# A change to a kernel

A Trainium2 kernel in raw Bass. Each change is traced through the code before it is run; then its result is given, and at the end why.

## The inputs

From the reference program:

~~~python
kernel_name = 'mk_conv_preact_d4_conv_nchw512_r2_907f02'
~~~

The reference program's inputs, by name, type and shape:

~~~text
x: float32 [16, 256, 32, 32]
L0_conv_w: float32 [256, 256]
L0_conv_bias: float32 [256]
L1_conv_w_v: float32 [32, 32, 8]
L1_conv_w1: float32 [16, 32, 8]
L1_conv_gn_gamma: float32 [128]
L1_conv_gn_beta: float32 [128]
L1_conv_w2: float32 [18, 16]
L1_conv_b2: float32 [18]
L2_conv_dw_w: float32 [256, 1, 3, 3]
L2_conv_dw_b: float32 [256]
L2_conv_bn1_g: float32 [256]
L2_conv_bn1_b: float32 [256]
L2_conv_bn1_m: float32 [256]
L2_conv_bn1_v: float32 [256]
L2_conv_pw_w: float32 [256, 256, 1, 1]
L2_conv_pw_b: float32 [256]
L2_conv_bn2_g: float32 [256]
L2_conv_bn2_b: float32 [256]
L2_conv_bn2_m: float32 [256]
L2_conv_bn2_v: float32 [256]
L3_conv_dw_w: float32 [256, 1, 3, 3]
L3_conv_dw_b: float32 [256]
L3_conv_ln_g: float32 [256]
L3_conv_ln_b: float32 [256]
L3_conv_off_w: float32 [256, 288]
L3_conv_off_b: float32 [288]
L3_conv_mask_w: float32 [256, 144]
L3_conv_mask_b: float32 [144]
L3_conv_in_w: float32 [256, 256]
L3_conv_in_b: float32 [256]
L3_conv_out_w: float32 [256, 256]
L3_conv_out_b: float32 [256]
~~~

## The kernel

This version passes the check below. Parts that the changes do not touch are left out, as marked.

~~~python
from contextlib import ExitStack
from itertools import count
import concourse.bass as bass
import numpy as np
from concourse import mybir
F32 = mybir.dt.float32
I32 = mybir.dt.int32
ALU = mybir.AluOpType
ACT = mybir.ActivationFunctionType
AX = mybir.AxisListType
P = 128
B, C, H, W = 16, 256, 32, 32
K = C // P
N = H * W
HALF = N // 2
HR = H // 2
TILES = N // P
TR = P // W
GN_EPS, LN_EPS, BN_EPS = 1e-5, 1e-5, 1e-5
DW_THRESH, PW_THRESH = 4.0, 0.001
TAPS = 9
G = 16
CG = C // G
OM = G * 3 * TAPS
TG = TILES * G
REACH = 3
E = 2 * REACH + 1
R = REACH + 1
D = 2 * R + 1
PADW = W + 2 * R
PADH = H + 2 * R
PIXELS = PADH * PADW
JB = 4
BW = W // JB
SLOTS = BW + 2 * R
HG = JB * G
QROWS = H // 4
Q = QROWS * W
SPAN = D * BW
XROW = D * BW * SLOTS * HG
PAIR = C + CG
FOUND = P
RING = 3
SAVED = 3
POINTS = TAPS * TG
TOP = 16
UNSET = 1000
FAR = 4096
LEAD = 3
END = 1 << 30
STEP = {"gn0": -LEAD, "L0": 3}
for _name, _after, _steps in (("L1", "L0", 16), ("dyn", "L1", 9), ("L2", "dyn", 11), ("pw", "L2", 9), ("L3", "pw", 4),
                              ("ln", "L3", 11), ("om", "ln", 5), ("sparse", "om", 8), ("end", "sparse", 4)):
    STEP[_name] = STEP[_after] + _steps
UNITS = 2 * D
BUILD_AT = [STEP["gn0"] + 2.3] + [STEP["L0"] + i for i in (1, 2, 4, 6, 8, 11)] + [STEP["L1"] + 4.5, STEP["dyn"] + 0.2] \
    + [STEP["L2"] + 3.5, STEP["pw"] + 1, STEP["pw"] + 2, STEP["L3"] + 3.5, STEP["ln"], STEP["ln"] + 2, STEP["ln"] + 3,
       STEP["om"] - 0.1, STEP["om"] + 4]
SECOND_HATS_AT = STEP["dyn"] + 1
FIRST_BAND_AT = STEP["om"] + 6
SAMPLE_AT = [STEP["L1"] + 1.1, STEP["L2"] + 2, STEP["L3"] + 2, STEP["om"] + 5]
RESULT_AT = [STEP["dyn"] + 1.1, STEP["pw"], STEP["ln"] - 1, STEP["end"]]
POINTERS_AT, PLACES_AT, VALUES_AT, TURNED_AT, MIXED_AT = (STEP["L0"] + i for i in (1.5, 4.5, 8.5, 9.5, 11.5))
def weave(*streams):
    at = [next(stream, END) for stream in streams]
    while min(at) < END:
        i = at.index(min(at))
        at[i] = next(streams[i], END)
COLS = {}
_at = 0
for _name, _n in (("q_bias", K), ("dw2_b", K), ("bn1_g", K), ("bn1_b", K), ("bn1_m", K), ("bn1_v", K),
                  ("pw_b", K), ("bn2_g", K), ("bn2_b", K), ("bn2_m", K), ("bn2_v", K), ("dw3_b", K),
                  ("ln_g", K), ("ln_b", K), ("out_b", K), ("t_gamma", 1), ("t_beta", 1),
                  ("dw2", K * TAPS), ("dw3", K * TAPS), ("b2", K * TAPS)):
    COLS[_name] = (_at, _n)
    _at += _n
NCOLS = _at
WTS = {}
_at = 0
for _name, _n in (("w0", C), ("wv", C), ("w1", P), ("pw", C), ("in_w", C), ("om_w", OM), ("out_w", C)):
    WTS[_name] = (_at, _n)
    _at += _n
NWTS = _at
CST = {}
_at = 0
for _name, _n in (("ident", P), ("group8", P), ("mean256", P), ("code", TG), ("tap_code", TAPS), ("earlier", P), ("pixel_code", Q), ("place", TOP), ("ones", TOP), ("group_code", G), ("floor_scale", 5), ("table_at", 3),
                  ("row_at", 2), ("step_scale", 2), ("step_shift", 2), ("partition", TOP), ("minus_e", E),
                  ("half", 2), ("eps", 1)):
    CST[_name] = (_at, _n)
    _at += _n
NCST = _at
def build(nc, x_in, weights_in, wout_in, w2x_in, cols_in, rows_in, consts_in, out, batches=B):
    ctx = ExitStack()
    with ctx:
        def sb(name, shape, dt=F32):
            return ctx.enter_context(nc.sbuf_tensor(name, shape, dt))
        def sem(name):
            return ctx.enter_context(nc.semaphore(name))
        def dram(name, shape):
            return nc.dram_tensor(name, shape, F32, kind="Internal").ap()
# ... lines 101 to 114 left out
        qx = sb("qx", [P, K * (H + 2) * (W + 2)])
        work = sb("work", [P, 4 * N])
        big = sb("big", [P, TILES, C])
        keys = sb("keys", [P, TAPS * TG])
        mout = sb("mout", [P, TAPS * TG])
# ... lines 120 to 122 left out
        spread = sb("spread", [P, 3, D, HG])
        partial = sb("partial", [P, 3 * E * HG + RING * D * HG])
        band = sb("band", [P, QROWS, SLOTS, HG])
        near = sb("near", [P, JB, C])
        samp = sb("samp", [P, 4, Q])
        mixed = sb("mixed", [P, 2, C])
        pixel = sb("pixel", [P, 2])
        onehot = sb("onehot", [P, Q])
        gat = sb("gat", [P, 2, PAIR])
        tops = sb("tops", [P, 2, TOP])
        res = sb("res", [P, K, Q])
        stats = sb("stats", [P, K, 2, 6])
        small = sb("small", [P, 64])
        rs = sb("rs", [P, 176])
        red = sb("red", [P, TG])
        table_idx = sb("table_idx", [P, 3], I32)
        row_idx = sb("row_idx", [P, 2], I32)
        fli = sb("fli", [P, 8], I32)
        zeros = sb("zeros", [P, P])
        tick = sb("tick", [1, 32])
        pdone = sb("pdone", [1, 1])
        runs = sb("runs", [P, 8])
        out_idx = sb("out_idx", [P, 3], I32)
        more_row = sb("more_row", [1, B])
        runs_i = sb("runs_i", [1, 2], I32)
        q = qx[:, 0:K * N].rearrange("p (k n) -> p k n", k=K)
        xvp = qx[:, :].rearrange("p (k h w) -> p k h w", k=K, h=H + 2)
        acc = work[:, 0:K * N].rearrange("p (k n) -> p k n", k=K)
        tr = work[:, K * N:K * N + N]
        e = tr[:, 0:K * C].rearrange("p (k n) -> p k n", k=K)
        et = tr[:, K * C:2 * K * C].rearrange("p (k n) -> p k n", k=K)
        pwm = tr[:, 0:K * C].rearrange("p (k n) -> p k n", k=K)
        tmp = work[:, 3 * N:4 * N].rearrange("p (b n) -> p b n", b=2)
        ranked = work[:, 0:TOP * FOUND].rearrange("p (j r) -> p j r", j=TOP)
        more = work[:, 0:N]
        more_at = work[:, N:2 * N]
        value = tmp[:, 0, 0:C]
        valueT = tmp[:, 0, C:2 * C].rearrange("p (k r) -> p k r", k=K)
        qT = big
        addend = partial[:, 0:3 * E * HG]
        ring = partial[:, 3 * E * HG:].rearrange("p (r n) -> p r n", r=RING)
        xflat = x[:, :, :].rearrange("p k n -> p (k n)")
        def cst_(name):
            a, n = CST[name]
            return cst[:, a:a + n]
        def col(name, i=0, n=1):
            return cols[:, COLS[name][0] + i:COLS[name][0] + i + n]
        def wt(name, k, a=0, n=None):
            s, m = WTS[name]
            return wts[:, k, s + a:s + a + (m if n is None else n)]
        ident = cst_("ident")
        ps = ctx.enter_context(nc.psum_tensor("ps", [P, 8, 512], F32))
        s_load = sem("s_weights_loaded")
        s_x = sem("s_x_loaded")
        s_zero = sem("s_border_zeroed")
        s_zeroed_dram = sem("s_dram_zeroed")
        s_vset = sem("s_vector_setup")
        s_gset = sem("s_pool_setup")
        s_v = sem("s_vector_chain")
        s_a = sem("s_scalar_hats")
        s_gstat = sem("s_channel_stats")
        s_gsum = sem("s_group_stats")
        s_var = sem("s_group_variance")
        s_rstd = sem("s_group_rstd")
        s_norm = sem("s_normed")
        s_q = sem("s_q_psum")
        s_qs = sem("s_q_sbuf")
        s_qt = sem("s_qT_psum")
        s_qta = sem("s_qT_sbuf")
        s_sc = sem("s_scores_psum")
        s_mx = sem("s_score_max")
        s_e = sem("s_exp_scores")
        s_et = sem("s_eT_psum")
        s_ets = sem("s_eT_sbuf")
        s_att = sem("s_attention_psum")
        s_x1 = sem("s_x_after_attention")
        s_t1 = sem("s_t_psum")
        s_tsc = sem("s_t_scale")
        s_tr = sem("s_t_relu")
        s_xv = sem("s_xv_psum")
        s_xvs = sem("s_xv_sbuf")
        s_xvz = sem("s_xv_border_zeroed")
        s_dw0 = sem("s_depthwise_first_tap")
        s_w = sem("s_kernel_psum")
        s_wu = sem("s_kernel_used")
        s_dw = sem("s_depthwise_done")
        s_h = sem("s_h_relu")
        s_pwm = sem("s_pruned_pointwise_weights")
        s_pw = sem("s_pointwise_psum")
        s_h2 = sem("s_h2_relu")
        s_xmid = sem("s_x_before_layer_3")
        s_xmidw = [sem(f"s_x_before_layer_3_in_dram_{i}") for i in range(SAVED)]
        s_flat = sem("s_normed_unbordered")
        s_xpr = sem("s_xproj_psum")
        s_xprs = sem("s_xproj_sbuf")
        s_imgw = [sem(f"s_img_in_dram_{i}") for i in range(SAVED)]
        s_dw3 = sem("s_depthwise3_done")
        s_mean = sem("s_ln_mean_psum")
        s_cent = sem("s_ln_centered")
        s_sq = sem("s_ln_squared")
        s_lvar = sem("s_ln_var_psum")
        s_sd = sem("s_ln_sd")
        s_xhat = sem("s_ln_normed")
        s_gelu = sem("s_gelu")
        s_om = sem("s_om_psum")
        s_oms = sem("s_om_sbuf")
        s_abs = sem("s_offsets_absolute")
        s_msub = sem("s_mask_minus_max")
        s_mexp = sem("s_mask_exp")
        s_keys = sem("s_far_point_keys")
        s_code = sem("s_point_codes")
        s_counted = sem("s_far_points_of_a_partition")
        s_total = sem("s_more_passes_counted")
        s_totals = sem("s_more_passes_psum")
        s_ask = sem("s_more_image_indices")
        s_keysin = sem("s_more_keys_loaded")
        s_row = sem("s_far_points_row_psum")
        s_runs = sem("s_more_passes")
        s_omd = sem("s_offsets_and_mask_in_dram")
        s_rv = sem("s_more_passes_chain")
        s_first = sem("s_first_pass_chain")
        s_cnt = [sem(f"s_points_taken_{i}") for i in range(2)]
# ... lines 245 to 276 left out
        N_LOAD = 6
        PHASE_LOADS = 16 * (QROWS + JB)
        ROWS_A_SLOT = UNITS // RING
        block = ctx.enter_context(nc.Block())
        def bank(b, n=512, at=0):
            return ps[:, b, at:at + n]
        def rows_of(t3, k, half):
            return t3[:, k, 1 + half * HR:1 + (half + 1) * HR, 1:1 + W]
        def shifted(t3, k, i, j, r0=0, nr=H):
            return t3[:, k, r0 + i:r0 + i + nr, j:j + W]
        def wait(eng, semaphore, value):
            if value > 0:
                eng.wait_ge(semaphore, value)
        def slot_of(n):
            return n % SAVED, n // SAVED + 1
        ticks = count()
        def wait_apart(eng, semaphore, value):
            eng.wait_ge(semaphore, value)
            if eng is nc.gpsimd:
                cell = next(ticks)
                eng.tensor_tensor(tick[:, cell:cell + 1], cst_("half")[0:1, 0:1], cst_("half")[0:1, 0:1], ALU.add)
        def run(side, taps, sample):
            for b in range(-1, batches + 1):
                streams = []
                if 0 <= b - 1:
                    streams.append(sample(b - 1))
                if 0 <= b < batches:
                    streams.append(taps(b))
                if b + 1 < batches:
                    streams.append(side(b + 1))
                weave(*streams)
        @block.sync
        def _(sp):
            def load_x(f):
                if f > 0:
                    slot, uses = slot_of(f - 1)
                    sp.wait_ge(s_xmidw[slot], uses * 16)
                sp.dma_start(x[:, :, :], x_in[bass.ds(f, 1)].rearrange("o (k p) n -> p (o k) n", p=P))\
                    .then_inc(s_x, 16)
# ... lines 316 to 338 left out
            def load_band(n, quarter):
                wait(sp, s_s, 4 * n + quarter)
                for yl in range(QROWS):
                    sp.dma_start(band[yl * BW:yl * BW + D * BW, yl, :, :].rearrange("p s h -> p (s h)"),
                                 taps_dram[n % 2, quarter * QROWS + yl]).then_inc(s_bl, 16)
                for j in range(JB):
                    sp.dma_start(near[:, j, :], img_dram[n, quarter * QROWS:quarter * QROWS + 2 * R + QROWS,
                                                         R + j * BW:R + (j + 1) * BW, :]).then_inc(s_bl, 16)
            def side(f):
                yield STEP["L3"] + 1
                slot, uses = slot_of(f)
                sp.wait_ge(s_xmid, f + 1)
                sp.dma_start(xmid_dram[slot], xflat).then_inc(s_xmidw[slot], 16)
                yield STEP["L3"] + 8
                if f == 0:
                    sp.wait_ge(s_zeroed_dram, 16 * fills)
                for t in range(TILES):
                    if t % 2 == 0:
                        yield STEP["L3"] + 8 + t // 2
                    sp.wait_ge(s_xprs, f * TILES + t + 1)
                    sp.dma_start(img_dram[f, R + t * TR:R + (t + 1) * TR, R:R + W, :], big[:, t, :])\
# ... lines 360 to 369 left out
            def taps(n):
                yield STEP["gn0"]
                wait(sp, s_bl, PHASE_LOADS * 4 * (n - 1))
                for u in range(UNITS):
                    yield BUILD_AT[u] + 0.5
# ... lines 375 to 392 left out
            def sample(n):
                slot, uses = slot_of(n)
                for quarter in range(4):
                    at = SAMPLE_AT[quarter]
                    yield at - 1
                    k = 4 * n + quarter
                    wait(sp, s_stored, 16 * k)
                    sp.wait_ge(s_xmidw[slot], uses * 16)
                    sp.dma_start(res[:, :, :], xmid_dram[slot].rearrange("p (k n) -> p k n", k=K)[:, :, quarter * Q:(quarter + 1) * Q])\
# ... lines 402 to 413 left out
        def _(pe):
            pe.wait_ge(s_load, 16 * N_LOAD)
            pe.wait_ge(s_zero, 6)
            def group_stats(stat, c):
                pe.wait_ge(s_gstat, stat)
                pe.matmul(bank(7, c), cst_("group8"), small[:, 0:c], start=True, stop=True).then_inc(s_gsum, 1)
            def product(b, w, t, signal):
                for k in range(K):
                    mm = pe.matmul(bank(b), w(k), t(k), start=(k == 0), stop=(k == K - 1))
                mm.then_inc(signal, 1)
            def half_of(t3, h):
                return lambda k: t3[:, k, h * HALF:(h + 1) * HALF]
            def side(f):
# ... lines 427 to 477 left out
                for i in range(K * TAPS * 2):
                    half, tap, h = i // (2 * TAPS), i // 2 % TAPS, i % 2
                    if i >= 4:
                        pe.wait_ge(s_wu, f * 2 * K * TAPS + i - 3)
                    pe.matmul(bank(4 + i % 4), w2x[:, half, tap, :], tr[:, h * HALF:(h + 1) * HALF],
                              start=True, stop=True).then_inc(s_w, 1)
# ... lines 484 to 523 left out
                yield STEP["sparse"] + 1
                wait(pe, s_res, 4 * (f - 2) + 3)
                first_ranks(0, f)
                pe.wait_ge(s_counted, f + 1)
                pe.matmul(ps[0:1, 2, 16:16 + P], runs[:, 0:1], ident, start=True, stop=True).then_inc(s_row, 1)
            def first_ranks(way, turn):
                pe.wait_ge(s_cnt[way], turn + 1)
                pe.matmul(bank(2, 1), cst_("earlier"), rs[:, 16:17], start=True, stop=True).then_inc(s_base[way], 1)
            def point_list(way, turn):
                pe.wait_ge(s_ranked[way], turn + 1)
                for j in range(TOP):
                    mm = pe.matmul(bank(2, 2, 8), ranked[:, j, :], tops[:, :, j], start=(j == 0), stop=(j == TOP - 1))
                mm.then_inc(s_list[way], 1)
            def turn_values(way, turn):
                pe.wait_ge(s_val[way], turn + 1)
                for k in range(K):
                    mm = pe.transpose(bank(3, FOUND, k * FOUND), value[:, k * P:(k + 1) * P], ident)
                mm.then_inc(s_vt[way], 1)
            def mix_values(way, turn):
                pe.wait_ge(s_vts[way], turn + 1)
                for k in range(K):
                    mm = pe.matmul(bank(2, C, 256), valueT[:, k, :], wt("out_w", k), start=(k == 0), stop=(k == K - 1))
                mm.then_inc(s_u[way], 1)
            def taps(n):
                yield STEP["gn0"] + 2.1
                point_list(0, n)
                yield TURNED_AT
                turn_values(0, n)
                yield MIXED_AT
                mix_values(0, n)
            def sample(n):
                for quarter in range(4):
                    yield SAMPLE_AT[quarter]
                    at = 4 * n + quarter
                    wait(pe, s_samp, at)
                    for b in range(2):
                        pe.matmul(bank(b), zeros[:, :], cst[:, 0:512], start=True, stop=False, skip_group_check=True)
                    pe.wait_ge(s_bl, PHASE_LOADS * (at + 1))
                    for gq in range(4):
                        for j in range(JB):
                            a, z = R if j == 0 else 0, SLOTS - R if j == JB - 1 else SLOTS
                            for s in range(4):
                                g = 4 * gq + s
# ... lines 567 to 573 left out
                    pe.wait_ge(s_oh, at + 1)
                    wait(pe, s_res, at - 1)
                    for half in range(2):
                        o = bank(2 + quarter % 2, Q, half * Q)
                        for gq in range(4):
                            pe.matmul(o, wout[:, gq, half * P:(half + 1) * P], samp[:, gq, :], start=(gq == 0), stop=False)
                        mm = pe.matmul(o, mixed[:, n % 2, half * P:(half + 1) * P], onehot[:, :], start=False, stop=True)
                    mm.then_inc(s_o, 1)
            run(side, taps, sample)
# ... lines 583 to 588 left out
            with pe.Fori(first, end) as it:
# ... lines 590 to 595 left out
                for k in range(K):
                    for h in range(2):
                        if k:
                            pe.wait_ge(s_new, it * 2 * K + h + 1)
                        pe.matmul(bank(2 + h), value[:, k * P:(k + 1) * P], more_at[:, h * HALF:(h + 1) * HALF],
                                  start=True, stop=True).then_inc(s_part, 1)
        @block.vector
        def _(ve):
# ... lines 604 to 630 left out
            ve.wait_ge(s_zero, 6)
            chain, weights_chain = [0], [0]
            def link(ins):
                chain[0] += 1
                ins.then_inc(s_v, 1)
                ve.wait_ge(s_v, chain[0])
            def build(ins):
                weights_chain[0] += 1
                ins.then_inc(s_wb, 1)
                return weights_chain[0]
            def side(f):
# ... lines 642 to 661 left out
                def group_norm(stat, start):
                    yield from moments(lambda k, h: x[:, k, h * HALF:(h + 1) * HALF], K, stat, start)
                def depthwise(dst, w, start, before):
                    ve.wait_ge(s_dw0, before + 2)
                    for tap in range(1, TAPS):
                        for k in range(K):
                            o = dst[:, k, :].rearrange("p (h w) -> p h w", h=H)
                            last = vec.scalar_tensor_tensor(out=o, in0=shifted(xp, k, tap // 3, tap % 3),
                                                            scalar=col(w, k * TAPS + tap), in1=o,
                                                            op0=ALU.mult, op1=ALU.add)
                            if tap == TAPS - 1:
                                last.then_inc(s_dw if w == "dw2" else s_dw3, 1)
                            else:
                                link(last)
                        if tap % 2 == 0:
                            yield start + tap // 2
                yield STEP["gn0"]
                ve.wait_ge(s_x, f * 16 + 16)
                yield from group_norm(f * 5 + 1, STEP["gn0"])
                yield STEP["L0"] + 10
                ve.wait_ge(s_sc, f + 1)
                vec.tensor_reduce(small[:, 32:34], bank(4).rearrange("p (m d) -> p m d", m=K), AX.X, ALU.max,
                                  negate=True).then_inc(s_mx, 1)
                yield STEP["L0"] + 12
                ve.wait_ge(s_e, f * 2 + 2)
                link(vec.reciprocal(small[:, 36:38], small[:, 34:36]))
                for j in range(4):
                    yield STEP["L0"] + 14 + j // 2
                    ve.wait_ge(s_att, f * 4 + j + 1)
                    o = x[:, j // 2, j % 2 * HALF:(j % 2 + 1) * HALF]
                    last = vec.scalar_tensor_tensor(out=o, in0=bank(4 + j), scalar=small[:, 36 + j // 2:37 + j // 2],
                                                    in1=o, op0=ALU.mult, op1=ALU.add)
                last.then_inc(s_x1, 1)
                ve.wait_ge(s_x1, f + 1)
                yield STEP["L1"]
                yield from group_norm(f * 5 + 2, STEP["L1"])
                yield STEP["L1"] + 5
                ve.wait_ge(s_t1, f * 2 + 2)
                yield from moments(lambda k, h: bank(4 + h), 1, f * 5 + 3, STEP["L1"] + 5)
                yield STEP["L1"] + 8
                ve.wait_ge(s_rstd, f * 9 + 5)
                link(vec.tensor_tensor(small[:, 40:41], col("t_gamma"), small[:, 28:29], ALU.mult))
                link(vec.tensor_tensor(small[:, 42:43], small[:, 12:13], small[:, 40:41], ALU.mult))
                vec.tensor_tensor(small[:, 41:42], col("t_beta"), small[:, 42:43], ALU.subtract).then_inc(s_tsc, 1)
                yield STEP["dyn"]
                ve.wait_ge(s_xvz, f + 1)
                ve.wait_ge(s_xvs, f * 4 + 4)
                summed = 0
                for i in range(K * TAPS * 2):
                    half, tap, h = i // (2 * TAPS), i // 2 % TAPS, i % 2
                    if i % 4 == 0:
                        yield STEP["dyn"] + i // 4 + 1
                    wait(ve, s_v, summed)
                    ve.wait_ge(s_w, f * 2 * K * TAPS + i + 1)
                    o = acc[:, half, h * HALF:(h + 1) * HALF]
                    t = o if tap == 0 else tmp[:, h, :]
                    vec.scalar_tensor_tensor(
                        out=t.rearrange("p (h w) -> p h w", w=W), in0=bank(4 + i % 4).rearrange("p (h w) -> p h w", w=W),
                        scalar=col("b2", half * TAPS + tap), in1=shifted(xvp, half, tap // 3, tap % 3, h * HR, HR),
                        op0=ALU.add, op1=ALU.mult).then_inc(s_wu, 1)
                    if h == 1 and tap > 0:
                        ve.wait_ge(s_wu, f * 2 * K * TAPS + i + 1)
                        o = acc[:, half, :]
                        chain[0] += 1
                        summed = chain[0]
                        vec.tensor_tensor(o, o, work[:, 3 * N:4 * N], ALU.add).then_inc(s_v, 1)
                yield STEP["dyn"] + 10
                ve.wait_ge(s_v, summed)
                link(vec.tensor_tensor(xflat, xflat, work[:, 0:K * N], ALU.add))
                yield STEP["L2"]
                yield from group_norm(f * 5 + 4, STEP["L2"])
                yield STEP["L2"] + 4
                yield from depthwise(acc, "dw2", STEP["L2"] + 4, f * 4)
                yield STEP["pw"] - 1
                ve.wait_ge(s_h, f * 2 + 2)
                for k in range(K):
                    last = vec.tensor_reduce(small[:, 44 + k:45 + k], q[:, k, :], AX.X, ALU.max)
                link(last)
                link(vec.tensor_scalar(small[:, 46:48], small[:, 44:46], DW_THRESH, None, ALU.is_ge))
                for k in range(K):
                    vec.tensor_scalar(pwm[:, k, :], wt("pw", k), small[:, 46 + k:47 + k], None, ALU.mult)\
                        .then_inc(s_pwm, 1)
                yield STEP["pw"] + 3
                ve.wait_ge(s_h2, f * 4 + 4)
                for k in range(K):
                    last = vec.tensor_reduce(small[:, 48 + k:49 + k], acc[:, k, :], AX.X, ALU.max)
                link(last)
                link(vec.tensor_scalar(small[:, 50:52], small[:, 48:50], PW_THRESH, None, ALU.is_ge))
                for k in range(K):
                    last = vec.scalar_tensor_tensor(out=x[:, k, :], in0=acc[:, k, :], scalar=small[:, 50 + k:51 + k],
                                                    in1=x[:, k, :], op0=ALU.mult, op1=ALU.add)
                last.then_inc(s_xmid, 1)
                ve.wait_ge(s_xmid, f + 1)
                yield STEP["L3"]
                yield from group_norm(f * 5 + 5, STEP["L3"])
                yield STEP["L3"] + 4
                yield from depthwise(q, "dw3", STEP["L3"] + 4, f * 4 + 2)
                for t in range(TILES):
                    if t % 4 == 0:
                        yield STEP["L3"] + 8 + t // 4
                    if t % 2 == 0:
                        ve.wait_ge(s_xpr, f * 4 + t // 2 + 1)
                    vec.tensor_tensor(big[:, t, :], bank(4 + t // 2, C, t % 2 * C), rows[:, 0:C], ALU.add)\
                        .then_inc(s_xprs, 1)
                yield STEP["ln"] + 1
                ve.wait_ge(s_mean, f * 2 + 2)
                for k in range(K):
                    for h in range(2):
                        o = q[:, k, h * HALF:(h + 1) * HALF]
                        last = vec.tensor_tensor(o, o, bank(4 + h), ALU.subtract)
                    last.then_inc(s_cent, 1)
                yield STEP["ln"] + 4
                ve.wait_ge(s_sd, f * 2 + 2)
                link(vec.reciprocal(tr, tr))
                for k in range(K):
                    vec.tensor_tensor(q[:, k, :], q[:, k, :], tr, ALU.mult).then_inc(s_xhat, 1)
                wait(ve, s_hx, 2 * f)
                wait(ve, s_hy, 2 * f)
                for t in range(TILES):
                    yield STEP["om"] + (t + 1) // 2
# ... lines 782 to 801 left out
                link(vec.tensor_tensor(qx[:, 0:POINTS], keys[:, :], mout[:, :], ALU.max))
                wait(ve, s_omd, f * 112)
                ve.wait_ge(s_code, f + 1)
                link(vec.scalar_tensor_tensor(out=keys[:, :], in0=qx[:, 0:POINTS], scalar=float(REACH), in1=qx[:, POINTS:2 * POINTS],
# ... lines 806 to 814 left out
            scaled, floored, larger = rs[:, 52:57], rs[:, 57:62], rs[:, 62:67]
            tap, cell, across, block, side_of = (floored[:, i:i + 1] for i in range(5))
            group, tile, tap_xy, home = rs[:, 67:68], rs[:, 68:69], rs[:, 69:71], rs[:, 71:73]
            table, pos, flr, spare2 = rs[:, 73:76], rs[:, 76:78], rs[:, 78:80], rs[:, 80:82]
# ... lines 819 to 822 left out
            def floor(dst, src, integer, larger, then):
                then(vec.tensor_copy(integer, src))
                then(vec.tensor_copy(dst, integer))
                then(vec.tensor_tensor(larger, dst, src, ALU.is_gt))
                then(vec.tensor_tensor(dst, dst, larger, ALU.subtract))
            def take(way, turn, then):
                if way:
                    vec.memset(small[0:1, 62:63], 0.0)
                then(vec.max(out=taken[:, 0:8], in_=keys[:, :]))
                then(vec.scalar_tensor_tensor(out=qx[:, 0:POINTS], in0=keys[:, :], scalar=taken[:, 7:8], in1=keys[:, :],
                                              op0=ALU.is_lt, op1=ALU.mult))
                if way:
                    vec.memset(small[0:1, 62:63], 0.0)
                then(vec.max(out=taken[:, 8:16], in_=qx[:, 0:POINTS]))
                vec.scalar_tensor_tensor(out=real, in0=taken, scalar=0.5, in1=cst_("ones"), op0=ALU.is_gt, op1=ALU.mult,
                                         accum_out=count).then_inc(s_cnt[way], 1)
            def rank(way, turn, then):
                ve.wait_ge(s_base[way], turn + 1)
                then(vec.tensor_copy(limit, bank(2, 1)))
                then(vec.tensor_scalar(ranks, cst_("place"), limit, None, ALU.add))
                then(vec.scalar_tensor_tensor(out=ranks, in0=real, scalar=-float(UNSET), in1=ranks, op0=ALU.mult, op1=ALU.add))
                vec.tensor_tensor(ranked, cst_("pixel_code")[:, 0:FOUND].rearrange("p (o r) -> p o r", o=1).broadcast_to([P, TOP, FOUND]),
                                  ranks.rearrange("p (j o) -> p j o", o=1).broadcast_to([P, TOP, FOUND]), ALU.is_equal)\
                    .then_inc(s_ranked[way], 1)
            def point_at(way, turn, then):
# ... lines 848 to 860 left out
                then(vec.scalar_tensor_tensor(out=group, in0=cell, scalar=-float(G), in1=ordinal, op0=ALU.mult, op1=ALU.add))
                then(vec.scalar_tensor_tensor(out=tile, in0=tap, scalar=-8.0, in1=cell, op0=ALU.mult, op1=ALU.add))
                then(vec.scalar_tensor_tensor(out=block, in0=tap, scalar=-2.0, in1=block, op0=ALU.mult, op1=ALU.add))
                then(vec.scalar_tensor_tensor(out=home[:, 0:1], in0=tile, scalar=float(BW), in1=side_of, op0=ALU.mult, op1=ALU.add))
                then(vec.scalar_tensor_tensor(out=home[:, 0:1], in0=block, scalar=float(TR - JB * BW), in1=home[:, 0:1],
                                              op0=ALU.mult, op1=ALU.add))
                then(vec.scalar_tensor_tensor(out=home[:, 1:2], in0=side_of, scalar=-float(H), in1=point[:, 1:2],
                                              op0=ALU.mult, op1=ALU.add))
                then(vec.scalar_tensor_tensor(out=tap_xy[:, 1:2], in0=across, scalar=-3.0, in1=tap, op0=ALU.mult, op1=ALU.add))
                then(vec.tensor_copy(tap_xy[:, 0:1], across))
                then(vec.scalar_tensor_tensor(out=tap_xy, in0=tap_xy, scalar=-1.0, in1=home, op0=ALU.add, op1=ALU.add))
            def pixels_at(way, turn, then):
# ... lines 873 to 877 left out
                then(vec.scalar_tensor_tensor(out=lin, in0=lin, scalar=float(G), in1=group, op0=ALU.mult, op1=ALU.add))
                then(vec.tensor_scalar(lin, lin, offset if way else float(turn * PIXELS * G), None, ALU.add))
                vec.tensor_scalar(row_idx[:, :], cst_("row_at"), lin, float(CG), ALU.add, ALU.mult)\
                    .then_inc(s_idx[way], 1)
# ... lines 882 to 890 left out
            def far_values(way, turn, then):
                corner = lambda k: gat[:, k // 2, k % 2 * C:k % 2 * C + CG]
                then(vec.tensor_scalar(values, corner(0), weight4[:, 0:1], None, ALU.mult))
                for k in range(1, 4):
                    then(vec.scalar_tensor_tensor(out=values, in0=corner(k), scalar=weight4[:, k:k + 1], in1=values,
                                                  op0=ALU.mult, op1=ALU.add))
                vec.tensor_tensor(value.rearrange("p (g c) -> p g c", g=G),
                                  hit.rearrange("p (g o) -> p g o", o=1).broadcast_to([P, G, CG]),
                                  values.rearrange("p (o c) -> p o c", o=1).broadcast_to([P, G, CG]), ALU.mult)\
                    .then_inc(s_val[way], 1)
            def keep_turned(way, turn):
                ve.wait_ge(s_vt[way], turn + 1)
                vec.tensor_copy(tmp[:, 0, C:2 * C], bank(3, K * FOUND)).then_inc(s_vts[way], 1)
            def new_limit(then):
                then(vec.tensor_scalar(hit, ranks, FOUND - 0.5, float(FAR), ALU.is_gt, ALU.mult))
                then(vec.tensor_tensor(hit, hit, taken, ALU.add))
                then(vec.tensor_reduce(limit, hit, AX.X, ALU.min))
            def links_of(semaphore, passes, per):
                k = [0]
                def then(ins):
                    k[0] += 1
                    ins.then_inc(semaphore, 1)
                    ve.wait_ge(semaphore, passes * per + k[0])
                return then, k
# ... lines 915 to 945 left out
            def rows_of_weights(n):
                for u in range(UNITS):
# ... lines 948 to 950 left out
                    if u % D == 0:
                        ve.wait_ge(s_hx, 2 * n + half + 1)
                        mask = om[:, 2, :, half * HG:(half + 1) * HG].rearrange("p (o m) a -> p o m a", o=1)
                        ve.wait_ge(s_wb, build(vec.tensor_tensor(hatx[:, :, :, :], hatx[:, :, :, :],
                                                                 mask.broadcast_to([P, E, TAPS, HG]), ALU.mult)))
                        ve.wait_ge(s_hy, 2 * n + half + 1)
                    near_i = [i for i in range(3) if abs(dx - (i - 1)) <= REACH]
                    def multiply(i, o):
                        ex = dx - (i - 1) + REACH
                        cells = hatx[:, ex, 3 * i:3 * i + 3, :].rearrange("p j (o a) -> p j o a", o=1).broadcast_to([P, 3, E, HG])
                        return build(vec.tensor_tensor(o, haty[:, :, 3 * i:3 * i + 3, :].rearrange("p e j a -> p j e a"),
                                                       cells, ALU.mult))
# ... lines 963 to 973 left out
                    o = ring[:, r, :].rearrange("p (d a) -> p d a", d=D)
                    wait(ve, s_w2[r], 16 * TR * (at // RING))
                    ve.wait_ge(s_wb, build(vec.tensor_tensor(o, spread[:, 0, :, :], spread[:, 1, :, :], ALU.add)))
                    vec.tensor_tensor(o, o, spread[:, 2, :, :], ALU.add).then_inc(s_wrow, 1)
                    ve.wait_ge(s_wrow, at + 1)
            def taps(n):
                streams = [far_points(n), rows_of_weights(n)]
                at = [next(stream, END) for stream in streams]
                while min(at) < END:
                    i = at.index(min(at))
                    yield at[i]
                    at[i] = next(streams[i], END)
            def sample(n):
                for quarter in range(4):
                    yield SAMPLE_AT[quarter] + 0.5
                    at = 4 * n + quarter
                    wait(ve, s_o, at)
                    vec.tensor_scalar(onehot[:, :], cst_("pixel_code"), float(quarter * Q), pixel[:, n % 2:n % 2 + 1],
                                      ALU.add, ALU.is_equal).then_inc(s_oh, 1)
# ... lines 993 to 1060 left out
        def _(ac):
# ... lines 1062 to 1064 left out
            absolutes = [0]
            def hats(n, half):
                wait(ac, s_wrow, n * UNITS + half * D)
                for c, hat, signal in ((0, hatx, s_hx), (1, haty, s_hy)):
                    for i in range(E):
                        absolutes[0] += 1
                        act.activation(hat[:, i, :, :], om[:, c, :, half * HG:(half + 1) * HG], ACT.Abs,
                                       bias=cst_("minus_e")[:, i:i + 1]).then_inc(s_a, 1)
                    ac.wait_ge(s_a, absolutes[0])
                    flat = hat[:, :, :, :].rearrange("p e m a -> p (e m a)")
                    act.activation(flat, flat, ACT.Relu, bias=1.0, scale=-1.0).then_inc(signal, 1)
            def side(f):
                def group_norm(i, start):
                    yield start + 3
                    ac.wait_ge(s_rstd, f * 9 + (2, 4, 7, 9)[i])
                    for k in range(K):
                        last = act.activation(xp[:, k, 1:1 + H, 1:1 + W], x[:, k, :].rearrange("p (h w) -> p h w", h=H),
                                              ACT.Identity, bias=small[:, 54 + k:55 + k], scale=small[:, 28 + k:29 + k])
                    last.then_inc(s_norm, 1)
                def first_tap(dst, w, bias, i):
                    ac.wait_ge(s_norm, f * 4 + i)
                    for k in range(K):
                        act.activation(dst[:, k, :].rearrange("p (h w) -> p h w", h=H), shifted(xp, k, 0, 0), ACT.Identity,
                                       bias=0.0 if bias is None else col(bias, k), scale=col(w, k * TAPS)).then_inc(s_dw0, 1)
                yield from group_norm(0, STEP["gn0"] - 1)
                for j in range(4):
                    yield STEP["L0"] + 1 + j
                    ac.wait_ge(s_q, f * 4 + j + 1)
                    act.activation(q[:, j // 2, j % 2 * HALF:(j % 2 + 1) * HALF], bank(4 + j), ACT.Identity,
                                   bias=col("q_bias", j // 2)).then_inc(s_qs, 1)
                yield STEP["L0"] + 5
# ... lines 1096 to 1110 left out
                def keep_xv(j, b):
                    ac.wait_ge(s_xv, f * 4 + j + 1)
                    act.activation(rows_of(xvp, j // 2, j % 2), bank(b).rearrange("p (h w) -> p h w", w=W),
                                   ACT.Copy).then_inc(s_xvs, 1)
# ... lines 1115 to 1120 left out
                act.activation(tr, ps[:, 4:6, :].rearrange("p b n -> p (b n)"), ACT.Relu, bias=small[:, 41:42],
                               scale=small[:, 40:41]).then_inc(s_tr, 1)
                yield STEP["dyn"]
                keep_xv(3, 4)
                yield from group_norm(2, STEP["L2"])
                first_tap(acc, "dw2", None, 3)
                yield STEP["pw"] - 2
                for k in range(K):
                    ac.wait_ge(s_dw, f * 2 + k + 1)
                    act.activation(q[:, k, :], acc[:, k, :], ACT.Relu, bias=col("dw2_b", k), scale=col("bn1_g", k))\
                        .then_inc(s_h, 1)
                for j in range(4):
                    yield STEP["pw"] + 1 + j // 2
                    ac.wait_ge(s_pw, f * 4 + j + 1)
                    act.activation(acc[:, j // 2, j % 2 * HALF:(j % 2 + 1) * HALF], bank(4 + j), ACT.Relu,
                                   bias=col("pw_b", j // 2), scale=col("bn2_g", j // 2)).then_inc(s_h2, 1)
                yield from group_norm(3, STEP["L3"])
                first_tap(q, "dw3", "dw3_b", 4)
                for k in range(K):
                    act.activation(acc[:, k, :].rearrange("p (h w) -> p h w", h=H), xp[:, k, 1:1 + H, 1:1 + W], ACT.Copy)\
                        .then_inc(s_flat, 1)
                yield STEP["ln"] + 1
                ac.wait_ge(s_xpr, f * 4 + 4)
                for k in range(K):
                    ac.wait_ge(s_cent, f * 2 + k + 1)
                    act.activation(acc[:, k, :], q[:, k, :], ACT.Square).then_inc(s_sq, 1)
                yield STEP["ln"] + 3
                for h in range(2):
                    ac.wait_ge(s_lvar, f * 2 + h + 1)
                    act.activation(tr[:, h * HALF:(h + 1) * HALF], bank(4 + h), ACT.Sqrt, bias=cst_("eps"))\
                        .then_inc(s_sd, 1)
                yield STEP["ln"] + 4
                for k in range(K):
                    ac.wait_ge(s_xhat, f * 2 + k + 1)
                    act.activation(acc[:, k, :].rearrange("p (x y) -> p y x", x=W), q[:, k, :].rearrange("p (y x) -> p y x", x=W),
                                   ACT.Gelu, bias=col("ln_b", k), scale=col("ln_g", k)).then_inc(s_gelu, 1)
                yield STEP["om"] + 6
                wait(ac, s_omd, f * 112)
                ac.wait_ge(s_msub, f + 1)
                mask = om[:, 2, :, :].rearrange("p m a -> p (m a)")
# ... lines 1161 to 1168 left out
            def taps(n):
                yield SECOND_HATS_AT
                hats(n, 1)
            def sample(n):
                for quarter in range(4):
                    yield SAMPLE_AT[quarter] + 3
                    at = 4 * n + quarter
                    ac.wait_ge(s_s, at + 1)
                    wait(ac, s_o, at)
                    act.activation(samp[:, :, :].rearrange("p g n -> p (g n)"), ps[:, 0:2, :].rearrange("p b n -> p (b n)"),
                                   ACT.Copy).then_inc(s_samp, 1)
            run(side, taps, sample)
        @block.gpsimd
        def _(po):
            pool = nc.gpsimd
            po.wait_ge(s_vset, 2)
            po.wait_ge(s_load, 16 * N_LOAD)
            for bn in ("bn1", "bn2"):
                pool.tensor_tensor(col(bn + "_v", 0, K), col(bn + "_v", 0, K), cst_("half")[:, 0:K], ALU.pow)\
                    .then_inc(s_gset, 1)
            po.wait_ge(s_vset, 12)
            def side(f):
                def rstd(stat, c):
                    done = f * 9 + {1: 0, 2: 2, 3: 4, 4: 5, 5: 7}[stat]
                    po.wait_ge(s_var, f * 5 + stat)
                    pool.tensor_tensor(small[:, 28:28 + c], small[:, 24:24 + c], cst_("half")[:, 0:c], ALU.pow)\
                        .then_inc(s_rstd, 1)
                    if stat != 3:
                        po.wait_ge(s_rstd, done + 1)
                        pool.tensor_tensor(small[:, 54:54 + c], small[:, 52:52 + c], small[:, 28:28 + c], ALU.mult)\
                            .then_inc(s_rstd, 1)
                yield STEP["gn0"] + 2
                rstd(1, K)
                yield STEP["L1"]
                po.wait_ge(s_x1, f + 1)
                pool.memset(qx[:, :], 0.0).then_inc(s_xvz, 1)
                yield STEP["L1"] + 2
                rstd(2, K)
                yield STEP["L1"] + 7
                rstd(3, 1)
                yield STEP["L2"] + 2
                rstd(4, K)
                yield STEP["L3"] + 2
                rstd(5, K)
                yield STEP["om"] + 1
                po.wait_ge(s_gelu, f * 2 + 2)
                pool.tensor_tensor(qx[:, POINTS:2 * POINTS].rearrange("p (m a) -> p m a", m=TAPS),
                                   cst_("code").rearrange("p (o a) -> p o a", o=1).broadcast_to([P, TAPS, TG]),
                                   cst_("tap_code").rearrange("p (m o) -> p m o", o=1).broadcast_to([P, TAPS, TG]), ALU.add)\
                    .then_inc(s_code, 1)
            points = img_dram.rearrange("s y x (c o) -> (s y x c) o", o=1)
            def gather_table(tables, signal):
                for c in range(3):
                    pool.indirect_dma_start(out=rs[:, 73 + c:74 + c], out_offset=None, in_=tables,
                                            in_offset=bass.IndirectOffsetOnAxis(ap=table_idx[:, c:c + 1], axis=0)).then_inc(signal, 16)
            def landed(count, signal, value):
                po.wait_ge(s_gat, count)
                pool.memset(pdone[:, :], 0.0).then_inc(signal, 1)
                po.inc_swdge_sem([s_gat], [count], mode="sub")
                wait_apart(po, signal, value)
            def gather_pixels(signal):
                for yk in range(2):
                    pool.indirect_dma_start(out=gat[:, yk, :], out_offset=None, in_=points,
                                            in_offset=bass.IndirectOffsetOnAxis(ap=row_idx[:, yk:yk + 1], axis=0)).then_inc(signal, 16)
            def taps(n):
                slot, uses = slot_of(n)
                yield POINTERS_AT
                po.wait_ge(s_omd, (n + 1) * 112)
                po.wait_ge(s_ptr[0], n + 1)
                gather_table(om_now[n % 2].rearrange("c p (n o) -> (c p n) o", o=1), s_got[0])
                yield PLACES_AT
                po.wait_ge(s_imgw[slot], uses * 16 * TILES)
                po.wait_ge(s_idx[0], n + 1)
                gather_pixels(s_gd[0])
            def nothing(n):
                yield END
            run(side, taps, nothing)
            po.wait_ge(s_stored, batches * 4 * 16)
            po.wait_ge(s_runs, 2)
            all_keys = keys_dram.rearrange("s p n -> (s p) n")
            tables = om_dram.rearrange("s c p (n o) -> (s c p n) o", o=1)
            planes = out.rearrange("s c n -> (s c) n")
            first = po.value_load(runs_i[0:1, 0:1], min_val=0, max_val=1 << 20)
            end = po.value_load(runs_i[0:1, 1:2], min_val=0, max_val=1 << 20)
            with po.Fori(first, end) as it:
                wait_apart(po, s_ask, it + 1)
                pool.indirect_dma_start(out=keys[:, :], out_offset=None, in_=all_keys,
                                        in_offset=bass.IndirectOffsetOnAxis(ap=out_idx[:, 0:1], axis=0)).then_inc(s_gat, 16)
                landed(16, s_keysin, it + 1)
                wait_apart(po, s_ptr[1], it + 1)
                gather_table(tables, s_gat)
                landed(48, s_got[1], it + 1)
                wait_apart(po, s_idx[1], it + 1)
                gather_pixels(s_gat)
                landed(32, s_gd[1], it + 1)
                wait_apart(po, s_onehot, it + 1)
                for k in range(K):
                    rows_at = bass.IndirectOffsetOnAxis(ap=out_idx[:, 1 + k:2 + k], axis=0)
                    pool.indirect_dma_start(out=more, out_offset=None, in_=planes, in_offset=rows_at).then_inc(s_gat, 16)
                    landed(16, s_old, it * K + k + 1)
                    wait_apart(po, s_new, it * 2 * K + 2 * k + 2)
                    pool.indirect_dma_start(out=planes, out_offset=rows_at, in_=more, in_offset=None).then_inc(s_gat, 16)
                    landed(16, s_back, it * K + k + 1)
            pool.memset(pdone[:, :], 0.0).then_inc(s_more, 1)
MORE_LINKS = 64
def consts():
    out = np.zeros((P, NCST), np.float32)
    def put(name, value):
        a, n = CST[name]
        out[:, a:a + n] = value
# ... lines 1279 to 1295 left out
    put("minus_e", REACH - np.arange(E))
    put("half", -0.5)
    put("eps", LN_EPS)
    return out
PERMS = ((0, 1, 2, 3, 4, 5, 6, 7), (3, 0, 1, 2, 5, 6, 7, 4), (2, 3, 0, 1, 6, 7, 4, 5), (1, 2, 3, 0, 7, 4, 5, 6),
         (4, 5, 6, 7, 0, 1, 2, 3), (5, 6, 7, 4, 3, 0, 1, 2), (6, 7, 4, 5, 2, 3, 0, 1), (7, 4, 5, 6, 1, 2, 3, 0))
def tap_perms():
    a = np.arange(TAPS).reshape(3, 3)
    turned = [a, np.rot90(a, 1), np.rot90(a, 2), np.rot90(a, 3),
              np.rot90(a.T, 3), np.rot90(a.T, 2), np.rot90(a.T, 1), a.T]
    return np.stack([t.reshape(-1) for t in turned])
def lay_out(inp):
    a = {k: np.asarray(v) for k, v in inp.items()}
    def chunks(w):
        return w.reshape(K, P, -1)
    def d4(w):
        perms = np.array(PERMS)
        full = w[:, :, perms]
        return full.transpose(1, 3, 0, 2).reshape(w.shape[1] * 8, w.shape[0] * 8)
# ... lines 1315 to 1320 left out
    parts = {"w0": a["L0_conv_w"].T, "wv": d4(a["L1_conv_w_v"]), "w1": d4(a["L1_conv_w1"]),
             "pw": a["L2_conv_pw_w"].reshape(C, C).T, "in_w": a["L3_conv_in_w"], "om_w": om_w, "out_w": a["L3_conv_out_w"]}
    weights = np.concatenate([chunks(parts[name]) for name in WTS], 2)
    perm = tap_perms()
# ... lines 1325 to 1330 left out
    b2 = np.tile(b2.transpose(1, 0, 2).reshape(8, K * TAPS), (P // 8, 1))
    def two(v):
        return v.reshape(K, P).T
    def taps(w):
        return w.reshape(K, P, TAPS).transpose(1, 0, 2).reshape(P, K * TAPS)
# ... lines 1336 to 1344 left out
    rows = np.tile(np.concatenate([a["L3_conv_in_b"], om_b])[None], (P, 1))
# ... lines 1346 to 1349 left out
def kernel(**inputs):
    import concourse.bacc as bacc
    from concourse.bass_utils import run_bass_kernel_spmd as run
    arrays = lay_out(inputs)
    nc = bacc.Bacc("TRN2", target_bir_lowering=False, num_devices=1)
    args = {k: nc.dram_tensor(k, v.shape, F32, kind="ExternalInput").ap() for k, v in arrays.items()}
    out = nc.dram_tensor("out", (B, C, N), F32, kind="ExternalOutput").ap()
    build(nc, out=out, **args)
    r = run(nc, [arrays], core_ids=[0])
    return r.results[0]["out"].reshape(B, C, H, W)
~~~

## The check

Each version is built for the chip and then run in the instruction-level simulator with its race detector on. The run must end, and the outputs must be finite and agree with the reference within bounds. A version can fail by a data race, a semaphore race, a deadlock, NaN or inf, wrong values, a read of memory that it has not written, or a refusal by the build. The simulator fills memory that was never written with NaN and refuses most reads of bytes that still belong to an earlier tile.

## Change 1, to the kernel above

~~~diff
--- before.py
+++ after.py
@@ -54,7 +54,7 @@
     STEP[_name] = STEP[_after] + _steps
 UNITS = 2 * D
 BUILD_AT = [STEP["gn0"] + 2.3] + [STEP["L0"] + i for i in (1, 2, 4, 6, 8, 11)] + [STEP["L1"] + 4.5, STEP["dyn"] + 0.2] \
-    + [STEP["L2"] + 3.5, STEP["pw"] + 1, STEP["pw"] + 2, STEP["L3"] + 3.5, STEP["ln"], STEP["ln"] + 2, STEP["ln"] + 3,
+    + [STEP["dyn"] + 6.5, STEP["dyn"] + 8.5, STEP["L2"] + 3.5, STEP["pw"] + 1, STEP["L3"] + 3.5, STEP["ln"], STEP["ln"] + 2,
        STEP["om"] - 0.1, STEP["om"] + 4]
 SECOND_HATS_AT = STEP["dyn"] + 1
 FIRST_BAND_AT = STEP["om"] + 6
@@ -159,6 +159,7 @@
         value = tmp[:, 0, 0:C]
         valueT = tmp[:, 0, C:2 * C].rearrange("p (k r) -> p k r", k=K)
         qT = big
+        products = (work[:, 3 * N:4 * N], big[:, 0:4, :].rearrange("p t n -> p (t n)"))
         addend = partial[:, 0:3 * E * HG]
         ring = partial[:, 3 * E * HG:].rearrange("p (r n) -> p r n", r=RING)
         xflat = x[:, :, :].rearrange("p k n -> p (k n)")
@@ -202,6 +203,7 @@
         s_xv = sem("s_xv_psum")
         s_xvs = sem("s_xv_sbuf")
         s_xvz = sem("s_xv_border_zeroed")
+        s_added = sem("s_tap_products_added")
         s_dw0 = sem("s_depthwise_first_tap")
         s_w = sem("s_kernel_psum")
         s_wu = sem("s_kernel_used")
@@ -706,27 +708,22 @@
                 yield STEP["dyn"]
                 ve.wait_ge(s_xvz, f + 1)
                 ve.wait_ge(s_xvs, f * 4 + 4)
-                summed = 0
+                adds = f * K * (TAPS - 1)
                 for i in range(K * TAPS * 2):
                     half, tap, h = i // (2 * TAPS), i // 2 % TAPS, i % 2
                     if i % 4 == 0:
                         yield STEP["dyn"] + i // 4 + 1
-                    wait(ve, s_v, summed)
                     ve.wait_ge(s_w, f * 2 * K * TAPS + i + 1)
                     o = acc[:, half, h * HALF:(h + 1) * HALF]
-                    t = o if tap == 0 else tmp[:, h, :]
+                    if tap > 0:
+                        wait(ve, s_added, adds + half * (TAPS - 1) + tap - 1 - len(products))
+                    t = o if tap == 0 else products[tap % 2][:, h * HALF:(h + 1) * HALF]
                     vec.scalar_tensor_tensor(
                         out=t.rearrange("p (h w) -> p h w", w=W), in0=bank(4 + i % 4).rearrange("p (h w) -> p h w", w=W),
                         scalar=col("b2", half * TAPS + tap), in1=shifted(xvp, half, tap // 3, tap % 3, h * HR, HR),
                         op0=ALU.add, op1=ALU.mult).then_inc(s_wu, 1)
-                    if h == 1 and tap > 0:
-                        ve.wait_ge(s_wu, f * 2 * K * TAPS + i + 1)
-                        o = acc[:, half, :]
-                        chain[0] += 1
-                        summed = chain[0]
-                        vec.tensor_tensor(o, o, work[:, 3 * N:4 * N], ALU.add).then_inc(s_v, 1)
                 yield STEP["dyn"] + 10
-                ve.wait_ge(s_v, summed)
+                ve.wait_ge(s_added, adds + K * (TAPS - 1))
                 link(vec.tensor_tensor(xflat, xflat, work[:, 0:K * N], ALU.add))
                 yield STEP["L2"]
                 yield from group_norm(f * 5 + 4, STEP["L2"])
@@ -1206,6 +1203,14 @@
                 rstd(2, K)
                 yield STEP["L1"] + 7
                 rstd(3, 1)
+                for half in range(K):
+                    for tap in range(1, TAPS):
+                        i = half * 2 * TAPS + 2 * tap + 1
+                        yield STEP["dyn"] + i // 4 + 1.1
+                        po.wait_ge(s_wu, f * 2 * K * TAPS + i + 1)
+                        added = f * K * (TAPS - 1) + half * (TAPS - 1) + tap - 1
+                        wait(po, s_added, added)
+                        pool.tensor_tensor(acc[:, half, :], acc[:, half, :], products[tap % 2], ALU.add).then_inc(s_added, 1)
                 yield STEP["L2"] + 2
                 rstd(4, K)
                 yield STEP["L3"] + 2
~~~

### Trace

1. Hunks in order.
- `BUILD_AT`: reschedules the second half of the `UNITS` weight builds, which use `spread`, `ring`, `s_wrow`.
- `products`: a pair of `[P, 1024]` views, `work[:, 3N:4N]` and `big[:, 0:4, :]`.
- `s_added`: a new semaphore.
- Vector dyn loop: the product goes to `products[tap % 2]`, with a wait on `s_added`; the vector add and the `s_v`/`summed` waits go.
- After the loop: `ve.wait_ge(s_added, adds + K * (TAPS - 1))` replaces the `s_v` wait.
- GpSimd side: 16 adds per frame into `acc`, waiting on `s_wu` and `s_added`, incrementing `s_added`.

2. `BUILD_AT` numbers. L0 = 3, L1 = 19, dyn = 28, L2 = 39, pw = 48, L3 = 52, ln = 63, om = 68. The old list holds 1 + 6 + 2 + 7 + 2 = 18 entries and the new one also holds 18, equal to `UNITS = 2 * D` = 18. The new tail is 34.5, 36.5, 42.5, 49, 55.5, 63, 65, 67.9, 72, which is ascending. Does unit 9, now at 34.5, come before its hats? `hats(n, 1)` is placed on the scalar engine at 29 and waits for `s_wrow` at n*18 + 9, which unit 8 at 28.2 supplies. Unit 9 then waits `s_hx` at 2n + 2. Producer positions precede consumer positions, so no cycle shows here. Part of `rows_of_weights` is left out; the ring reuse keeps its `s_w2` wait.

3. Legality and shapes. `big` is `[P, 8, 256]`, so `big[:, 0:4, :]` gives 1024 contiguous fp32 elements. `work[:, 3 * N:4 * N]` is 1024 as well, and so is `acc[:, half, :]`. The GpSimd add touches only SBUF; the PSUM operand `bank(4 + i % 4)` stays on the vector engine, which the Trainium skill allows. No new SBUF tensor is allocated.

4. Is `big` free during dyn? It holds `qT` in L0, and the vector engine has passed `ve.wait_ge(s_sc, f + 1)`, the scores product, before dyn. The lines producing `qT` and reading it are partly left out (`side`), so a later reader cannot be excluded from them. The next writer in the printed lines is the vector engine's own `big[:, t, :]` at L3 + 8, after the wait for all 16 adds. On that side the reuse is ordered.

5. Product ready before the add? For half 0, tap 1, i = 3 and GpSimd waits for `s_wu` at f*36 + 4. Increments come from the vector engine only, one per instruction, so count 4 includes both halves of tap 0 (i = 0, 1) and of tap 1 (i = 2, 3). For half 1, tap 8, i = 18 + 17 = 35 and the wait is f*36 + 36. The vector queue is strict FIFO, as the Trainium skill's PSUM page states, and the consumer waits on completion counts. The read of new data and of the tap-0 `acc` is ordered.

6. Add after add on GpSimd. Add number g = half*8 + tap - 1 waits for `s_added` at f*16 + g, and the count becomes f*16 + g + 1 when it completes. The read-modify-write chain on `acc` is therefore serial, with a semaphore wait between consecutive adds.

7. Is a product buffer reused only after its add has read it? Taps 1 to 8 alternate parity 1, 0, ..., 0, and half 1 begins at parity 1, so add g uses the same buffer as add g - 2. By step 6, add g - 2 is finished only when `s_added` reaches f*16 + g - 1. The vector wait is `adds + half * (TAPS - 1) + tap - 1 - len(products)` = f*16 + g - 2, one lower.

8. First trips at f = 0.
- Tap 1, g = 0: value -2, skipped by `if value > 0`; writes `big`.
- Tap 2, g = 1: value -1, skipped; writes `work[:, 3N:4N]`.
- Tap 3, g = 2: value 0, skipped; writes `big` again, while add 0 may still be reading tap 1 from it. A wait of 1 would be needed.
- Tap 4, g = 3: waits 1, which is add 0 done; it overwrites the buffer of add 1, which needs count 2.
- Half 1, tap 1, g = 8: waits 6, needs 7 for add 6.
- Last, g = 15: waits 13, needs 14.

Frames f > 0 behave alike, since `adds` = 16f shifts both sides.

9. Could another wait close it? Before tap 3 the vector engine waits for `s_w` at f*36 + i + 1. The PE matmul producing that waits on `s_wu`, which vector instructions increment. Neither depends on GpSimd. The interleaved `rows_of_weights` waits use `s_hx`, `s_hy`, `s_wb`, `s_w2`, `s_wrow`; the printed ones come from scalar, vector and DMA work, not from these adds. The `STEP` positions only order instructions within each engine's stream. The removed `wait(ve, s_v, summed)` was what protected the product buffer before. So the write-after-read is unordered.

10. Is overlap likely in time? By the Trainium skill's GPSIMD page, a two-input fp32 op costs about 2.6 cycles an element at 1.2 GHz, so 1024 elements take roughly 2.2 µs. A 512-element vector op at one element a cycle takes around 0.7 µs, or about 1.4 µs per tap. The adds lag behind the products, so tap 3 plausibly starts writing `big` before add 0 ends.

11. Remaining places. The final `xflat` add waits for f*16 + 16, all adds. No deadlock: the vector waits ask for fewer adds than it has already fed, since g - 2 adds need only products through g - 3. `s_added` is incremented by GpSimd alone, in a serial chain, and never cleared.

12. Forecast: the build should go through, and the detector should meet unordered accesses to `big[:, 0:4, :]` in the first frame, at tap 3's vector write against GpSimd's read for tap 1. The missing order holds on every schedule because the wait is one count short. Wrong values could follow from the same fault, but the data race ranks first.

Verdict before the run: it fails with a data race (chance of passing: 3 in 100).

### Result

The version failed with a data race.

~~~text
RaceCondition: Single-core race (core 0)
WRITE(big) without proper synchronization with prior op READ(big) which is Pool instruction #14, but this WRITE is only synchronized with Pool instructions through #13.
Prior Instruction I-26975 :  PL TensorTensor wait:S[s_kernel_used]>=4 out=[dt.float32@work_set:[[4096, 128], [1, 1024]]] in=[dt.float32@work_set:[[4096, 128], [1, 1024]], dt.float32@big_set:[[2048, 128], [1, 1024]]] op=AluOpType.add  update:S[s_tap_products_added]++1
Current Instruction I-12374 : DVE TensorScalarPtr wait:S[s_kernel_psum]>=7 out=[dt.float32@big_set:[[2048, 128], [1, 512]]] in=[dt.float32@ps_set+3072:[[4096, 128], [1, 512]], dt.float32@cols_set+71:[[86, 128], [1, 1]], dt.float32@qx_set+34:[[2312, 128], [34, 16], [1, 32]]] op0=AluOpType.add reverse0=False op1=AluOpType.mult reverse1=False apply_transpose=False is_tensor_scalar_addr=False is_scalar_tensor_tensor=True is_tensor_tensor_scan=False negate_second_output=False  update:S[s_kernel_used]++1
~~~

## Trying a fix

Steps 7 and 8 found this. Pool instruction #14, waiting `s_kernel_used`>=4, is tap 1's add; the DVE write waiting `s_kernel_psum`>=7 is i = 6, tap 3. The threshold must be f*16 + g - 1, so the extra `- 1` in the `s_added` wait goes.

~~~diff
--- before.py
+++ after.py
@@ -717,5 +717,5 @@
                     o = acc[:, half, h * HALF:(h + 1) * HALF]
                     if tap > 0:
-                        wait(ve, s_added, adds + half * (TAPS - 1) + tap - 1 - len(products))
+                        wait(ve, s_added, adds + half * (TAPS - 1) + tap - len(products))
                     t = o if tap == 0 else products[tap % 2][:, h * HALF:(h + 1) * HALF]
                     vec.scalar_tensor_tensor(
~~~

Tap 3 of frame 0 now waits for one add and the last tap of half 1 for 15, so every buffer write follows the read two adds earlier. That add needs only products already issued, so no cycle arises, and no space is added. The remaining risk is an omitted reader of `big` or `qT`, or a `spread`/`ring` order disturbed by the moved builds, hidden behind this race; the printed waits make it small. Chance of passing: 88 in 100.

The patched version passed the check.

The patched version passed in the simulator, which confirms the wait one count higher; it was not run on a chip. The patch cures the fault and keeps both buffers and the Pool adds. It gives up only the unsafe overlap of a product with the add two before it. The forecast's "the last tap of half 1 for 15" is wrong: in frame 0, 8 + 8 - 2 makes it 14. The `BUILD_AT` hunk was not tested alone.

## Why change 1 failed

A buffer shared by two engines may be overwritten only when the write is ordered after its last read, here by a semaphore wait that counts that read or something ordered after it. The count that such a wait needs comes from the code. The Trainium skill says engines run in parallel and synchronize only through semaphores, so a chip is exposed to a real overwrite as well; whether the timing corrupts a value is not run. In the passing kernel, `wait(ve, s_v, summed)` guarded the single buffer, and the add ran on the vector engine.

The trace in hindsight. The forecast was right, and steps 7 and 8 decided it. Step 4 rested partly on left-out lines for the readers of `big` during dyn; the patched version passing in the simulator settles that doubt for the simulator, and likewise the schedule shift of step 2 as part of the whole version. Step 10's overlap of about 2.2 µs against 1.4 µs is an estimate, not run.

To carry over. When a change alternates two buffers between a producer and a consumer on different engines, work out the count that proves the consumer of two turns earlier has finished, and compare it with the wait on the first trip that reuses a buffer. Here the third product needs one completed add, so a wait of 0 there exposes the off-by-one.
